# Row selection for the two directly picked tiles of graph 0: float32r parts and one-hots in place of three bfloat16 parts, with the scratch memory laid out again

A Trainium2 kernel in raw Bass, reviewed for correctness before it was run.

## The reference

~~~python
import numpy as np
import jax
import jax.numpy as jnp
def _softmax(x, axis=-1):
    return jax.nn.softmax(x, axis=axis)
def _gelu(x):
    return jax.nn.gelu(x, approximate=True)
def _silu(x):
    return jax.nn.silu(x)
def _sigmoid(x):
    return jax.nn.sigmoid(x)
def _layernorm(x, axis=-1, eps=1e-05):
    m = jnp.mean(x, axis=axis, keepdims=True)
    v = jnp.var(x, axis=axis, keepdims=True)
    return (x - m) / jnp.sqrt(v + eps)
def _scatter_add(tgt, idx, src, axis=0):
    return tgt.at[idx].add(src)
def _segment_sum(src, seg, n):
    return jax.ops.segment_sum(src, seg, n)
kernel_name = 'mk_adj_resnorm_d4_adj_r2_6f4469'
def setup_inputs(seed: int=0):
    np.random.seed(seed)
    _w = jnp.asarray
    def _rec_inputs():
        import jax
        import jax.numpy as jnp
        _gk = jax.random.key(seed)
        x = -0.0005146 + 1 * jax.random.normal(jax.random.fold_in(_gk, 1), (8, 1024, 128), jnp.float32)
        _a = jax.random.bernoulli(jax.random.fold_in(_gk, 2), 0.015625, (8, 1024, 1024))
        adj = _a.astype(jnp.int32)
        return (x, adj)
    x, adj = _rec_inputs()
    def _L0_gnn_setup():
        import jax, jax.numpy as jnp
        import numpy as np
        B, N, C, OUT, S = (4, 1024, 128, 128, 25)
        DENSITY = 0.008
        key = jax.random.key(seed)
        kA, kX, kW = jax.random.split(key, 3)
        A = jax.random.bernoulli(kA, DENSITY, (B, N, N)).astype(jnp.int32)
        X = jax.random.normal(kX, (B, N, C), dtype=jnp.float32)
        W = jax.random.normal(kW, (2 * C, OUT), dtype=jnp.float32) * np.float32(1.0 / np.sqrt(2 * C))
        b = jnp.zeros((OUT,), dtype=jnp.float32)
        return {'A': A, 'X': X, 'W': W, 'b': b}
    _L0_gnn_all = _L0_gnn_setup()
    _L0_gnn_in = {k: v for k, v in _L0_gnn_all.items() if k in ('W', 'b')}
    del _L0_gnn_all
    def _L1_gnn_setup():
        import jax, jax.numpy as jnp
        import numpy as np
        ALPHA = 0.2
        SCALE_ATT = 1.0
        NEG_MASK = -9000000000000000.0
        key = jax.random.key(seed)
        k1, k2, k3, k4 = jax.random.split(key, 4)
        B, N, Din, Dout = (32, 512, 128, 128)
        h = jax.random.normal(k1, (B, N, Din), dtype=jnp.float32)
        adj = jax.random.randint(k2, (B, N, N), 0, 2, dtype=jnp.int32)
        W = jax.random.normal(k3, (Dout, Din), dtype=jnp.float32) * (1.0 / np.sqrt(Din))
        b = jnp.zeros((Dout,), dtype=jnp.float32)
        a = jax.random.normal(k4, (2 * Dout,), dtype=jnp.float32) * 0.1
        return {'h': h, 'adj': adj, 'W': W, 'b': b, 'a': a}
    _L1_gnn_all = _L1_gnn_setup()
    _L1_gnn_in = {k: v for k, v in _L1_gnn_all.items() if k in ('W', 'b', 'a')}
    del _L1_gnn_all
    def _L2_gnn_setup():
        import jax, jax.numpy as jnp
        import numpy as np
        ALPHA = 0.2
        NEG_BIG = -9000000000000000.0
        key = jax.random.key(seed)
        k1, k2, k3, k4 = jax.random.split(key, 4)
        B, N, Fin, Fout = (16, 512, 128, 128)
        h = jax.random.normal(k1, (B, N, Fin), dtype=jnp.float32)
        adj = jax.random.randint(k2, (B, N, N), 0, 2, dtype=jnp.int32)
        def xavier(k, shape, gain=1.414):
            fan_in, fan_out = (shape[0], shape[1])
            bound = gain * np.sqrt(6.0 / (fan_in + fan_out))
            return jax.random.uniform(k, shape, jnp.float32, -bound, bound)
        W = xavier(k3, (Fin, Fout))
        a = xavier(k4, (2 * Fout, 1))
        return {'h': h, 'adj': adj, 'W': W, 'a': a}
    _L2_gnn_all = _L2_gnn_setup()
    _L2_gnn_in = {k: v for k, v in _L2_gnn_all.items() if k in ('W', 'a')}
    del _L2_gnn_all
    def _L3_gnn_setup():
        import jax, jax.numpy as jnp
        import numpy as np
        B, N, H = (64, 512, 128)
        NEG = -1000.0
        key = jax.random.key(seed)
        k = jax.random.split(key, 6)
        s = 1.0 / np.sqrt(H).astype(np.float32)
        return {'inputs': jax.random.normal(k[0], (B, N, H), dtype=jnp.float32), 'dep_adjs': jax.random.randint(k[1], (B, N, N), 0, 2, dtype=jnp.int32), 'att_W': jax.random.normal(k[2], (H, H), dtype=jnp.float32) * s, 'W0': jax.random.normal(k[3], (H, H), dtype=jnp.float32) * s, 'b0': jnp.zeros((H,), dtype=jnp.float32), 'W1': jax.random.normal(k[4], (H, H), dtype=jnp.float32) * s, 'b1': jnp.zeros((H,), dtype=jnp.float32)}
    _L3_gnn_all = _L3_gnn_setup()
    _L3_gnn_in = {k: v for k, v in _L3_gnn_all.items() if k in ('att_W', 'W0', 'b0', 'W1', 'b1')}
    del _L3_gnn_all
    return {'x': x, 'adj': adj, 'L0_gnn_W': _L0_gnn_in['W'], 'L0_gnn_b': _L0_gnn_in['b'], 'L1_gnn_W': _L1_gnn_in['W'], 'L1_gnn_b': _L1_gnn_in['b'], 'L1_gnn_a': _L1_gnn_in['a'], 'L2_gnn_W': _L2_gnn_in['W'], 'L2_gnn_a': _L2_gnn_in['a'], 'L3_gnn_att_W': _L3_gnn_in['att_W'], 'L3_gnn_W0': _L3_gnn_in['W0'], 'L3_gnn_b0': _L3_gnn_in['b0'], 'L3_gnn_W1': _L3_gnn_in['W1'], 'L3_gnn_b1': _L3_gnn_in['b1']}
def reference(x, adj, L0_gnn_W, L0_gnn_b, L1_gnn_W, L1_gnn_b, L1_gnn_a, L2_gnn_W, L2_gnn_a, L3_gnn_att_W, L3_gnn_W0, L3_gnn_b0, L3_gnn_W1, L3_gnn_b1):
    import jax
    import jax.numpy as jnp
    def _L0_gnn_ref(A, X, W, b):
        import jax, jax.numpy as jnp
        import numpy as np
        B, N, C, OUT, S = (4, 1024, 128, 128, 25)
        DENSITY = 0.008
        mask = A != 0
        neg_inf = jnp.float32(-jnp.inf)
        pri = -jnp.arange(N, dtype=jnp.float32)
        scores = jnp.where(mask, pri, neg_inf)
        vals, idx = jax.lax.top_k(scores, S)
        valid = vals > neg_inf
        feats = jax.vmap(lambda x, i: x[i])(X, idx)
        feats = jnp.where(valid[..., None], feats, neg_inf)
        agg = feats.max(axis=2)
        degree = mask.sum(axis=-1)
        agg = jnp.where((degree <= S)[..., None], jnp.maximum(agg, 0.0), agg)
        h = jnp.concatenate([X, agg], axis=-1)
        out = jax.nn.relu(jnp.einsum('bnf,fo->bno', h, W) + b)
        return out
    def _L1_gnn_ref(h, adj, W, b, a):
        import jax, jax.numpy as jnp
        import numpy as np
        ALPHA = 0.2
        SCALE_ATT = 1.0
        NEG_MASK = -9000000000000000.0
        z = jnp.einsum('bnd,od->bno', h, W) + b
        Dout = z.shape[-1]
        a1, a2 = (a[:Dout], a[Dout:])
        s1 = jnp.einsum('bnd,d->bn', z, a1)
        s2 = jnp.einsum('bnd,d->bn', z, a2)
        e = jax.nn.leaky_relu(s1[:, :, None] + s2[:, None, :], negative_slope=ALPHA)
        e = jnp.where(adj > 0, e, NEG_MASK) * SCALE_ATT
        attention = jax.nn.softmax(e, axis=-1)
        h_prime = jnp.einsum('bij,bjd->bid', attention, z)
        return jax.nn.elu(h_prime)
    def _L2_gnn_ref(h, adj, W, a):
        import jax, jax.numpy as jnp
        import numpy as np
        ALPHA = 0.2
        NEG_BIG = -9000000000000000.0
        Fout = W.shape[1]
        Wh = jnp.einsum('bnf,fo->bno', h, W)
        a1, a2 = (a[:Fout, 0], a[Fout:, 0])
        f1 = Wh @ a1
        f2 = Wh @ a2
        e = jax.nn.leaky_relu(f1[:, :, None] + f2[:, None, :], negative_slope=ALPHA)
        attention = jnp.where(adj > 0, e, jnp.float32(NEG_BIG))
        attention = jax.nn.softmax(attention, axis=2)
        h_prime = jnp.einsum('bij,bjo->bio', attention, Wh)
        return jax.nn.elu(h_prime)
    def _L3_gnn_ref(inputs, dep_adjs, att_W, W0, b0, W1, b1):
        import jax, jax.numpy as jnp
        import numpy as np
        B, N, H = (64, 512, 128)
        NEG = -1000.0
        mask = jnp.where(dep_adjs == 1, 0.0, NEG).astype(inputs.dtype)
        q = jnp.einsum('bnh,hk->bnk', inputs, att_W)
        score = jnp.einsum('bnk,bmk->bnm', q, inputs) / jnp.sqrt(jnp.asarray(H, inputs.dtype))
        att_adjs = jax.nn.softmax(score + mask, axis=-1)
        x = inputs
        for W, b in ((W0, b0), (W1, b1)):
            xw = jnp.einsum('bnh,hk->bnk', x, W) + b
            x = jnp.tanh(jnp.einsum('bnm,bmk->bnk', att_adjs, xw))
        return x
    x = _layernorm(x + _L0_gnn_ref(adj, x, L0_gnn_W, L0_gnn_b), axis=-1)
    x = _layernorm(x + _L1_gnn_ref(x, adj, L1_gnn_W, L1_gnn_b, L1_gnn_a), axis=-1)
    x = _layernorm(x + _L2_gnn_ref(x, adj, L2_gnn_W, L2_gnn_a), axis=-1)
    x = _layernorm(x + _L3_gnn_ref(x, adj, L3_gnn_att_W, L3_gnn_W0, L3_gnn_b0, L3_gnn_W1, L3_gnn_b1), axis=-1)
    return x
_drawn_inputs = setup_inputs
def setup_inputs(seed=0):
    import zlib
    import numpy as np
    out = dict(_drawn_inputs(seed))
    spreads = {'L0_gnn_b': (0.0, 0.1),
     'L1_gnn_b': (0.0, 0.1),
     'L3_gnn_b0': (0.0, 0.1),
     'L3_gnn_b1': (0.0, 0.1)}
    factors = {}
    for name, (base, spread) in spreads.items():
        noise = np.random.default_rng([zlib.crc32(name.encode()), seed]).standard_normal(out[name].shape)
        drawn = base * np.exp(spread * noise) if base else spread * noise
        out[name] = jnp.asarray(drawn.astype(out[name].dtype))
    for name, factor in factors.items():
        out[name] = (out[name] * factor).astype(out[name].dtype)
    return out
~~~

## The kernel before

This version passed the check below.

Parts that the change does not touch are left out, as marked.

~~~python
import concourse.bass as bass
from concourse import mybir
from contextlib import ExitStack
F32 = mybir.dt.float32
BF16 = mybir.dt.bfloat16
F16 = mybir.dt.float16
I32 = mybir.dt.int32
U32 = mybir.dt.uint32
U8 = mybir.dt.uint8
ALU = mybir.AluOpType
ACT = mybir.ActivationFunctionType
AX = mybir.AxisListType
P = 128
SAMPLES = 25
NEG_SLOPE = 0.2
EPS = 1e-5
GROUP = 4
TOP = 32
PARTS = 3
HALF = 4
RING = 4
LOWEST = -3.0e38
CHOSEN = (2, 3)
PICK = 4
PICKS = -(-SAMPLES // PICK)
RSQRT_GUESS = float(0x5f3759df)
class Signal:
    def __init__(self, ctx, nc, name, per, unit=1, ahead=0):
        self.sem = ctx.enter_context(nc.semaphore(name))
        self.per, self.unit, self.ahead = per, unit, ahead
    def at(self, b, k):
        return b * (self.per * self.unit) + (k + self.ahead) * self.unit
    def raised_by(self, instruction):
        return instruction.then_inc(self.sem, self.unit)
class Steps:
    def __init__(self, eng):
        self.settle = eng.drain
    def done(self, instruction):
        pass
    def link(self, instruction):
        self.settle()
FEED = {0: (1, 2), 1: (1, 3), 2: (2, 0), 3: (2, 1)}
SIDE = {"layer 0": [("keys", 1, 1)],
        "gat 1": [("members", 1, 1)],
        "gat 1 heads": [("keys", 1, 2)],
        "gat 2": [("members", 1, 2)],
        "gat 2 heads": [("keys", 1, 3), ("pool", 1, 0)],
        "attention": [("members", 1, 3), ("pool", 1, 1)],
        "steps": [("pool", 1, 2), ("keys", 2, 0), ("members", 2, 0), ("pool", 1, 3), ("pool", 1, 4),
                  ("pool", 1, 5)],
        "end": [("pool", 1, 6), ("pool", 1, 7)]}
def exists(b, ahead, graphs, in_loop):
    return in_loop or b + ahead < graphs
def build_graph_layers(nc, x, adj, w0, b0, w1, b1, a1, w2, a2, watt, w3a, b3a, w3b, b3b, out):
    B, N, C = x.shape
    T = N // P
    PAIRS = T // 2
    G = N // GROUP
    GP = P // GROUP
    LOOPED = B - 2
    assert C == P and T % RING == 0 and LOOPED % 2 == 0
    x_rows = x.rearrange("b n c -> (b n) c")
    x_tiles = x.rearrange("b (t p) c -> b p t c", p=P)
    out_tiles = out.rearrange("b (t p) c -> b p t c", p=P)
    adj_tiles = adj.rearrange("b (t p) m -> b t p m", p=P)
    with ExitStack() as ctx:
        def sb(name, shape, dt=F32):
            return ctx.enter_context(nc.sbuf_tensor(name, shape, dt))
        def ps(name, shape, dt=F32):
            return ctx.enter_context(nc.psum_tensor(name, shape, dt))
        def signal(name, per, unit=1, ahead=0):
            return Signal(ctx, nc, name, per, unit, ahead)
        ident = sb("ident", [P, P])
        ident_bf = sb("ident_bf", [P, P], BF16)
        ones = sb("ones", [P, P])
        pack_w = sb("pack_w", [P, GP], BF16)
        group_key = sb("group_key", [P, G])
        w0_sb = sb("w0_sb", [P, 2, P])
        bias_in = sb("bias_in", [PARTS, 4, 1, P])
        bias_parts = sb("bias_parts", [PARTS, 4, 1, P], BF16)
        ones_bf = sb("ones_bf", [PARTS, P], BF16)
        gat_w = [sb(f"gat_w{l}", [P, P]) for l in range(2)]
        gat_wt = [sb(f"gat_wt{l}", [P, P]) for l in range(2)]
        gat_a = [sb(f"gat_a{l}", [P, 2]) for l in range(2)]
        gat_srow = [sb(f"gat_srow{l}", [P, 2, P]) for l in range(2)]
        b1_row = sb("b1_row", [1, P])
        b1_col = sb("b1_col", [P, 1])
        score_bias = sb("score_bias", [P, 2])
        neg_score_bias = sb("neg_score_bias", [P, 2])
        watt_sb = sb("watt_sb", [P, P])
        w3_sb = [sb(f"w3_sb{l}", [P, P]) for l in range(2)]
        node_id_i = sb("node_id_i", [P, T], I32)
        node_id = sb("node_id", [P, T])
        ident_h = sb("ident_h", [P, P], F16)
        list_h = sb("list_h", [P, SAMPLES], F16)
        adj_in = sb("adj_in", [P, 2, N], I32)
        adj_bf = sb("adj_bf", [P, 2, N], BF16)
        adj_u8 = [sb(f"adj_u8{i}", [P, T, N], U8) for i in range(2)]
        adj_t = [sb(f"adj_t{i}", [P, T, N], BF16) for i in range(2)]
        degree = [sb(f"degree{i}", [P, T]) for i in range(2)]
        isolated = [sb(f"isolated{i}", [P, T]) for i in range(2)]
        connected = [sb(f"connected{i}", [P, T]) for i in range(2)]
        pool_floor = [sb(f"pool_floor{i}", [P, T]) for i in range(2)]
        keys = sb("keys", [P, 2, G])
        top_keys = sb("top_keys", [P, 2, TOP])
        top_int = sb("top_int", [P, 2, TOP], I32)
        top_base = sb("top_base", [P, 2, TOP], I32)
        top_bit = sb("top_bit", [P, GROUP, 2, TOP], I32)
        members = sb("members", [P, 2, GROUP, TOP])
        top_members = sb("top_members", [P, 2, TOP])
        missing = sb("missing", [P, 2, SAMPLES])
        row_base = sb("row_base", [P, 1])
        row_f = sb("row_f", [P, 2, SAMPLES])
        rows = sb("rows", [P, T, SAMPLES], U32)
        gathered = sb("gathered", [P, RING, SAMPLES * C])
        pooled = sb("pooled", [P, T, C])
        xs = [sb(f"xs{i}", [P, T, C]) for i in range(2)]
        xt = sb("xt", [P, N])
        row_gain = sb("row_gain", [P, N])
        queries = row_gain
        work = sb("work", [P, 3, N])
        relu_part = work[:, 0, :].rearrange("p (t c) -> p t c", t=T)
        exp_part = work[:, 1, :].rearrange("p (t c) -> p t c", t=T)
        probs_t = sb("probs_t", [P, T, N])
        pooled_t = probs_t[:, 0, :]
        x_parts = [probs_t[:, i, 0:N // 2].bitcast(BF16) for i in range(PARTS)]
        x_rest = probs_t[:, 3, :]
        id_row = [probs_t[:, i, N // 2:N // 2 + PICK * P // 2].bitcast(F16) for i in range(2)]
        best_t = probs_t[:, 2, N // 2:N // 2 + P]
        pick_max = probs_t[:, 3, 0:PICKS * P].rearrange("p (g n) -> p g n", g=PICKS)
        one_hot = [[probs_t[:, 4 + 2 * i + j // 4, j % 4 * 256:j % 4 * 256 + 256].bitcast(BF16) for j in range(T)]
                   for i in range(2)]
        bias_rest = work[0:PARTS, 2, 0:4 * P].rearrange("p (b a c) -> p b a c", b=4, a=1)
        bias_part = work[0:PARTS, 2, 4 * P:6 * P].bitcast(BF16).rearrange("p (b a c) -> p b a c", b=4, a=1)
        gat_arep = [work[:, 0, l * 2 * P:(l + 1) * 2 * P].rearrange("p (h c) -> p h c", h=2) for l in range(2)]
        b1_rep = work[:, 1, 0:P]
        group_key_i = row_gain[:, 0:G].bitcast(I32)
        values = sb("values", [P, T, C + 1])
        head = xt[:, :].rearrange("p (t c) -> p t c", t=T)
        iso_row = sb("iso_row", [1, N])
        x_sum = sb("x_sum", [P, 2])
        value_sum = sb("value_sum", [1, C + 1])
        n_nodes = sb("n_nodes", [1, 1])
        top_score = sb("top_score", [P, 2])
        recip_diag = sb("recip_diag", [P, 2, P])
        neg_top = sb("neg_top", [P, 1])
        crest = sb("crest", [P, 1])
        row_shift = sb("row_shift", [P, 1])
        col_shift = sb("col_shift", [P, 1])
        col_gap = sb("col_gap", [P, T])
        col_gain = sb("col_gain", [P, T])
        recip = sb("recip", [P, T])
        neg_max = sb("neg_max", [P, T])
        row_sum = sb("row_sum", [P, T])
        stats = sb("stats", [P, T, 6])
        moments = sb("moments", [P, T, 2])
        rstd = sb("rstd", [P, T])
        spread = sb("spread", [P, T])
        guess = sb("guess", [P, T], I32)
        error = sb("error", [P, T])
        offset = sb("offset", [P, T])
        turn = ps("turn", [P, T, P], BF16)
        packed = ps("packed", [P, 2, G])
        big = ps("big", [P, 4 * 512])
        side = ps("side", [P, N])
        low, high = big[:, 0:N], big[:, N:2 * N]
        low_t = low.rearrange("p (t c) -> p t c", t=T)
        high_t = high.rearrange("p (t c) -> p t c", t=T)
        heads = big[:, :].rearrange("p (t c) -> p t c", t=T)
        side_t = side[:, :].rearrange("p (t c) -> p t c", t=T)
# ... lines 171 to 173 left out
        x_split = ctx.enter_context(nc.semaphore("x_split"))
# ... lines 175 to 182 left out
        weights = ctx.enter_context(nc.semaphore("weights"))
        consts = ctx.enter_context(nc.semaphore("consts"))
        reps_ready = ctx.enter_context(nc.semaphore("reps_ready"))
        setup_psum = ctx.enter_context(nc.semaphore("setup_psum"))
        setup_done = ctx.enter_context(nc.semaphore("setup_done"))
# ... lines 188 to 198 left out
        gathers_begun = ctx.enter_context(nc.semaphore("gathers_begun"))
# ... lines 200 to 239 left out
        N_CONST = 8 + GROUP
        loads = [(w0_sb[:, :, :], w0.rearrange("(h p) o -> p h o", p=P)),
# ... lines 242 to 246 left out
                 (watt_sb[:, :], watt), (w3_sb[0][:, :], w3a), (w3_sb[1][:, :], w3b),
                 ] + [(bias_in[:, i, :, :], bias.rearrange("(a b c) -> a b c", a=1, b=1).to_broadcast([PARTS, 1, P]))
                      for i, bias in enumerate((b0, b1, b3a, b3b))]
        WEIGHTS_IN = 16 * len(loads)
        @block.sync
        def _(sp):
            def load_adj(b, t):
                if not (isinstance(b, int) and b == 0 and t < 2):
                    sp.wait_ge(adj_narrowed.sem, adj_narrowed.at(b, t - 1))
                adj_loaded[t % 2].raised_by(sp.dma_start(adj_in[:, t % 2, :], adj_tiles[b, t]))
# ... lines 257 to 323 left out
        def _(act):
# ... lines 325 to 335 left out
            def take_turned(b, slot, t):
                act.wait_ge(adj_turned.sem, adj_turned.at(b, t + 1))
                adj_t_ready.raised_by(nc.scalar.copy(adj_t[slot][:, :, t * P:(t + 1) * P], turn[:, :, :]))
            def feed(b, slot, layer, part, in_loop):
                ahead, pair = FEED[layer]
                if exists(b, ahead, B, in_loop):
# ... lines 342 to 448 left out
            for pair in range(3):
                first_feed(0, pair)
            act.wait_ge(setup_psum, 1)
            for l in range(2):
                nc.scalar.copy(gat_wt[l][:, :], side[:, l * P:(l + 1) * P])
# ... lines 454 to 456 left out
            nc.scalar.mul(neg_score_bias[:, 1:2], side[:, 256:257], 0.0).then_inc(setup_done, 1)
            act.wait_ge(setup_psum, 2)
            for l in range(2):
                last = nc.scalar.copy(gat_srow[l][:, :, :], high[:, l * 2 * P:(l + 1) * 2 * P].rearrange(
# ... lines 461 to 483 left out
        def _(pe):
# ... lines 485 to 527 left out
            def gat(b, slot, layer, in_loop):
# ... lines 529 to 562 left out
                for j in range(T):
                    pe.wait_ge(gat_probs.sem, gat_probs.at(b, l * T + j + 1))
                    for t in range(T):
                        last = nc.tensor.matmul(heads[:, t, 0:C + 1], probs_t[:, j, t * P:(t + 1) * P],
                                                values[:, j, :], start=False, stop=(j == T - 1),
                                                skip_group_check=True)
                        if j == T - 1 and t % 2 == 1:
                            gat_heads.raised_by(last)
                feed(b, slot, layer, in_loop)
            def graph(b, slot, in_loop):
                pe.wait_ge(x_loaded[slot].sem, x_loaded[slot].at(b, 2 - slot))
                if not (isinstance(b, int) and b == 0):
                    pe.wait_ge(att_tanh.sem, att_tanh.at(b, 0))
                turn_x(b, slot, 0)
# ... lines 577 to 610 left out
                def first_step(h, tiles):
                    for m in tiles:
                        last = nc.tensor.matmul(low[:, halves[h]], values[:, m, 0:C], probs_t[:, m, halves[h]],
                                                start=(m == 0), stop=(m == T - 1))
                    return last
                for t in range(T + 2):
# ... lines 617 to 627 left out
                    if t >= 2:
# ... lines 629 to 631 left out
                        for m in range(T):
                            last = nc.tensor.matmul(side_t[:, m, :], work[:, (t - 2) % 3, m * P:(m + 1) * P],
                                                    recip_diag[:, t % 2, :], start=True, stop=True)
                        att_turned.raised_by(last)
# ... lines 636 to 643 left out
                for t in range(T):
                    for m in range(T):
                        last = nc.tensor.matmul(low_t[:, t, :], probs_t[:, m, t * P:(t + 1) * P], values[:, m, 0:C],
                                                start=(m == 0), stop=(m == T - 1))
                    if t % HALF == HALF - 1:
                        att_heads.raised_by(last)
                feed(b, slot, 3, in_loop)
            pe.wait_ge(consts, N_CONST)
            pe.wait_ge(setup_done, 1)
            for pair in range(3):
                feed_pair(0, 0, pair)
            pe.wait_ge(weights, WEIGHTS_IN)
            pe.wait_ge(reps_ready, 1)
            for l in range(2):
                nc.tensor.transpose(side[:, l * P:(l + 1) * P], gat_w[l][:, :], ident[:, :])
            for h in range(2):
                last = nc.tensor.matmul(side[:, 256:257], b1_rep, gat_a[0][:, h:h + 1],
                                        start=(h == 0), stop=(h == 1))
            last.then_inc(setup_psum, 1)
            pe.wait_ge(setup_done, 2)
            for l in range(2):
                w = gat_w[0] if l == 0 else gat_wt[1]
                for h in range(2):
                    last = nc.tensor.matmul(high[:, (2 * l + h) * P:(2 * l + h + 1) * P], w[:, :],
                                            gat_arep[l][:, h, :], start=True, stop=True)
            last.then_inc(setup_psum, 1)
            pe.wait_ge(setup_done, 3)
            def pick_rows(i):
                def spread_ids(g):
                    if i or g >= 2:
                        pe.wait_ge(ids_ready.sem, ids_ready.at(i, g - 1))
                    for k in range(PICK * g, min(PICK * g + PICK, SAMPLES)):
                        last = nc.tensor.matmul(id_psum[(i + g) % 2][:, k % PICK * P:(k % PICK + 1) * P],
                                                list_h[:, k:k + 1].to_broadcast([P, P]), ident_h[:, :],
                                                start=True, stop=True)
                    ids_spread.raised_by(last)
                pe.wait_ge(list_ready.sem, list_ready.at(i, 1))
                spread_ids(0)
                spread_ids(1)
                for g in range(PICKS):
                    w = min(PICK, SAMPLES - PICK * g) * P
                    pe.wait_ge(one_hot_ready.sem, one_hot_ready.at(i, g + 1))
                    if i or g >= 2:
                        pe.wait_ge(pick_maxed.sem, pick_maxed.at(i, g - 1))
                    for j in range(T):
                        for part in range(PARTS):
                            last = nc.tensor.matmul(picked[(i + g) % 2][:, 0:w], x_parts[part][:, j * P:(j + 1) * P],
                                                    one_hot[(i + g) % 2][j][:, 0:w],
                                                    start=(j == 0 and part == 0),
                                                    stop=(j == T - 1 and part == PARTS - 1))
                    picked_ready.raised_by(last)
                    if g + 2 < PICKS:
                        spread_ids(g + 2)
                pe.wait_ge(best_ready.sem, best_ready.at(i, 1))
                best_turned.raised_by(nc.tensor.transpose(side[:, 0:P], best_t, ident[:, :]))
            feed_pair(0, 0, 3)
            pe.wait_ge(x_split, 1)
            for i in range(len(CHOSEN)):
                pick_rows(i)
                feed_pair(1, 1, i)
            pe.wait_ge(rows_pooled.sem, rows_pooled.at(0, CHOSEN[-1] + 1))
            with pe.Fori(0, LOOPED // 2) as two:
                graph(two * 2, 0, True)
                graph(two * 2 + 1, 1, True)
            for b in range(LOOPED, B):
                graph(b, b % 2, False)
        @block.vector
        def _(dve):
            steps = Steps(dve)
            done, settle, link = steps.done, steps.settle, steps.link
            def bc(ap, shape):
                return ap.to_broadcast(shape)
            def top_32(dst, src):
                for k in range(0, TOP, 8):
                    if k:
                        for i in range(2):
                            done(nc.vector.match_replace(out=src[i], in_to_replace=dst[:, i, k - 8:k],
                                                         in_values=src[i], imm_value=0.0))
                        settle()
                    for i in range(2):
                        done(nc.vector.max(dst[:, i, k:k + 8], src[i]))
                    settle()
            def find_keys(b, slot, pair):
                two = slice(2 * pair, 2 * pair + 2)
                dve.wait_ge(packed_ready.sem, packed_ready.at(b, pair + 1))
                nc.vector.tensor_scalar(isolated[slot][:, two], degree[slot][:, two], 0.0, None, ALU.is_equal)
                nc.vector.tensor_scalar(connected[slot][:, two], degree[slot][:, two], 0.0, None, ALU.is_gt)
                nc.vector.tensor_scalar(pool_floor[slot][:, two], degree[slot][:, two], float(SAMPLES), LOWEST,
                                        ALU.is_gt, ALU.mult)
# ... lines 733 to 739 left out
            def find_members(b, slot, pair):
                two = slice(2 * pair, 2 * pair + 2)
                link(nc.vector.tensor_copy(top_int[:, :, :], top_keys[:, :, :]))
                done(nc.vector.tensor_scalar(top_base[:, :, :], top_int[:, :, :], GROUP, 2,
                                             ALU.logical_shift_right, ALU.logical_shift_left))
# ... lines 745 to 748 left out
                for bit in range(GROUP):
                    done(nc.vector.scalar_tensor_tensor(out=members[:, :, bit, :], in0=top_base[:, :, :],
                                                        scalar=float(bit), in1=top_bit[:, bit, :, :],
                                                        op0=ALU.subtract, op1=ALU.mult))
                settle()
                top_32(top_members, [members[:, i, :, :].rearrange("p g k -> p (g k)") for i in range(2)])
                first = top_members[:, :, 0:SAMPLES]
                link(nc.vector.scalar_tensor_tensor(out=missing[:, :, :], in0=first, scalar=0.0,
                                                    in1=bc(top_members[:, :, 0:1], [P, 2, SAMPLES]),
                                                    op0=ALU.is_equal, op1=ALU.mult))
                link(nc.vector.tensor_tensor(row_f[:, :, :], missing[:, :, :], first, ALU.add))
                link(nc.vector.tensor_scalar(row_f[:, :, :], row_f[:, :, :], -1.0, float(N), ALU.mult, ALU.add))
                rows_ready.raised_by(nc.vector.tensor_scalar(rows[:, two, :], row_f[:, :, :], float(N - 1),
                                                             row_base[:, 0:1], ALU.min, ALU.add))
                if pair == PAIRS - 1:
                    dve.wait_ge(rows_ready.sem, rows_ready.at(b, PAIRS))
                    link(nc.vector.tensor_scalar(row_base[:, :], row_base[:, :], float(N), None, ALU.add))
            def pool_tile(b, slot, t):
                ring = rows_gathered[t % RING]
                skipped = sum(c % RING == t % RING and not (isinstance(b, int) and b == 0 and c > t)
                              for c in CHOSEN)
                dve.wait_ge(ring.sem, ring.at(b, (t // RING + 1 - skipped) * SAMPLES))
                if t == 0 and not (isinstance(b, int) and b == 0):
                    dve.wait_ge(pooled_turned.sem, pooled_turned.at(b, 0))
                link(nc.vector.tensor_reduce(
                    pooled[:, t, :], gathered[:, t % RING, :].rearrange("p (k c) -> p c k", k=SAMPLES), AX.X, ALU.max))
                rows_pooled.raised_by(nc.vector.tensor_scalar(
# ... lines 776 to 785 left out
            def layer_norm(slot):
# ... lines 787 to 789 left out
                settle()
                link(nc.vector.tensor_scalar(spread[:, :], moments[:, :, 1], EPS, None, ALU.add))
                link(nc.vector.tensor_scalar(guess[:, :], spread[:, :].bitcast(I32), 1, None,
                                             ALU.logical_shift_right))
                link(nc.vector.tensor_scalar(rstd[:, :].bitcast(I32), guess[:, :], -1.0, RSQRT_GUESS,
                                             ALU.mult, ALU.add))
                for _ in range(3):
                    link(nc.vector.tensor_tensor(error[:, :], rstd[:, :], rstd[:, :], ALU.mult))
                    link(nc.vector.scalar_tensor_tensor(out=error[:, :], in0=error[:, :], scalar=-0.5,
                                                        in1=spread[:, :], op0=ALU.mult, op1=ALU.mult))
                    link(nc.vector.scalar_tensor_tensor(out=rstd[:, :], in0=error[:, :], scalar=1.5,
                                                        in1=rstd[:, :], op0=ALU.add, op1=ALU.mult))
                norm_scale.raised_by(nc.vector.scalar_tensor_tensor(
                    out=offset[:, :], in0=moments[:, :, 0], scalar=-1.0, in1=rstd[:, :],
                    op0=ALU.mult, op1=ALU.mult))
                for t in range(T // 2):
                    last = nc.vector.tensor_scalar(xs[slot][:, t, :], xs[slot][:, t, :], moments[:, t, 0:1],
                                                   rstd[:, t:t + 1], ALU.subtract, ALU.mult)
                x_normed.raised_by(last)
            def gat(b, slot, layer, in_loop):
                side_work(b, slot, f"gat {layer}", in_loop)
                l = layer - 1
                dve.wait_ge(col_row_psum.sem, col_row_psum.at(b, layer))
                col_row_read.raised_by(nc.vector.tensor_reduce(top_score[:, 1:2], high, AX.X, ALU.max))
                dve.wait_ge(row_psum.sem, row_psum.at(b, layer))
                link(nc.vector.tensor_reduce(top_score[:, 0:1], low, AX.X, ALU.max))
                link(nc.vector.tensor_scalar(neg_top[:, :], top_score[:, 1:2], -1.0, neg_score_bias[:, l:l + 1],
                                             ALU.mult, ALU.add))
                dve.wait_ge(cols_psum.sem, cols_psum.at(b, layer))
                cols = side[:, 0:2 * T].rearrange("p (t h) -> p h t", h=2)
                done(nc.vector.tensor_scalar(col_gap[:, :], cols[:, 1, :], score_bias[:, l:l + 1], neg_top[:, 0:1],
# ... lines 821 to 825 left out
                shifts_ready.raised_by(nc.vector.tensor_scalar(col_shift[:, :], crest[:, :], NEG_SLOPE - 1.0, None,
                                                               ALU.mult))
                dve.wait_ge(row_gain_ready.sem, row_gain_ready.at(b, layer))
                for j in range(T):
                    gat_probs.raised_by(nc.vector.scalar_tensor_tensor(
                        out=probs_t[:, j, :], in0=row_gain[:, :], scalar=col_gain[:, j:j + 1],
                        in1=adj_t[slot][:, j, :], op0=ALU.max, op1=ALU.mult))
                side_work(b, slot, f"gat {layer} heads", in_loop)
                for t in range(0, T, 2):
                    dve.wait_ge(gat_heads.sem, gat_heads.at(b, (l * T + t) // 2 + 1))
                    gat_recip.raised_by(nc.vector.reciprocal(recip[:, t:t + 2], heads[:, t:t + 2, C]))
                for h in range(2):
                    tiles = slice(4 * h, 4 * h + 4)
                    dve.wait_ge(elu_ready.sem, elu_ready.at(b, 2 * l + h + 1))
                    link(nc.vector.scalar_tensor_tensor(out=xs[slot][:, tiles, :], in0=relu_part[:, tiles, :],
                                                        scalar=-1.0, in1=xs[slot][:, tiles, :],
                                                        op0=ALU.add, op1=ALU.add))
                    link(nc.vector.scalar_tensor_tensor(out=xs[slot][:, tiles, :], in0=exp_part[:, tiles, :],
                                                        scalar=1.0, in1=xs[slot][:, tiles, :],
                                                        op0=ALU.min, op1=ALU.add))
                    half_stats(slot, h)
                layer_norm(slot)
            def graph(b, slot, in_loop):
                flat = xs[slot][:, :, :].rearrange("p t c -> p (t c)")
                side_work(b, slot, "layer 0", in_loop)
                for h in range(2):
                    dve.wait_ge(sage_psum.sem, sage_psum.at(b, h + 1))
                    link(nc.vector.scalar_tensor_tensor(out=flat[:, halves[h]], in0=low[:, halves[h]], scalar=0.0,
                                                        in1=flat[:, halves[h]], op0=ALU.max, op1=ALU.add))
                    half_stats(slot, h)
# ... lines 856 to 859 left out
                for t in range(T + 1):
                    if t < T:
                        dve.wait_ge(logits_psum.sem, logits_psum.at(b, t + 1))
                        row_max.raised_by(nc.vector.tensor_reduce(neg_max[:, t:t + 1], (low, high)[t % 2], AX.X,
                                                                  ALU.max, negate=True))
                    if t >= 1:
                        dve.wait_ge(att_exp.sem, att_exp.at(b, t))
                        att_masked.raised_by(nc.vector.scalar_tensor_tensor(
                            out=work[:, (t - 1) % 3, :], in0=adj_u8[slot][:, t - 1, :],
                            scalar=isolated[slot][:, t - 1:t], in1=work[:, (t - 1) % 3, :],
                            op0=ALU.add, op1=ALU.mult, accum_out=row_sum[:, t - 1:t]))
                        settle()
                        link(nc.vector.reciprocal(recip[:, t - 1:t], row_sum[:, t - 1:t]))
                        if t >= 3:
                            dve.wait_ge(att_turned.sem, att_turned.at(b, t - 2))
                        diag_ready.raised_by(nc.vector.tensor_scalar(
                            recip_diag[:, (t + 1) % 2, :], ident[:, :], recip[:, t - 1:t], None, ALU.mult))
                side_work(b, slot, "steps", in_loop)
                for h in range(2):
                    dve.wait_ge(att_tanh.sem, att_tanh.at(b, 2 + h + 1))
                    link(nc.vector.tensor_tensor(
                        flat[:, halves[h]], flat[:, halves[h]],
                        head[:, HALF * h:HALF * h + HALF, :].rearrange("p t c -> p (t c)"), ALU.add))
# ... lines 883 to 885 left out
            x_normed.raised_by(nc.vector.memset(row_base[:, :], 0.0))
            dve.wait_ge(consts, N_CONST)
            settle()
            dve.wait_ge(setup_done, 1)
            for pair in range(2):
                find_keys(0, 0, pair)
                find_members(0, 0, pair)
            dve.wait_ge(weights, WEIGHTS_IN)
            for l in range(2):
                for h in range(2):
                    nc.vector.tensor_copy(gat_arep[l][:, h, :], bc(gat_a[l][:, h:h + 1], [P, P]))
            nc.vector.tensor_copy(b1_rep, bc(b1_col[:, 0:1], [P, P])).then_inc(reps_ready, 1)
            nc.vector.memset(ones_bf[:, :], 1.0)
            for k in range(PARTS):
                link(nc.vector.tensor_copy(bias_part, bias_in[:, :, :, :] if k == 0 else bias_rest))
                link(nc.vector.tensor_tensor(bias_rest, bias_in[:, :, :, :] if k == 0 else bias_rest, bias_part,
                                             ALU.subtract))
                if k == 0:
                    last = nc.vector.tensor_scalar(bias_parts[:, :, :, :], bias_part, ident[0:PARTS, 0:1], None,
                                                   ALU.mult)
                else:
                    last = nc.vector.scalar_tensor_tensor(
                        out=bias_parts[:, :, :, :], in0=bias_part, scalar=ident[0:PARTS, k:k + 1],
                        in1=bias_parts[:, :, :, :], op0=ALU.mult, op1=ALU.add)
                settle()
            def make_one_hot(i, g):
                w = min(PICK, SAMPLES - PICK * g) * P
                dve.wait_ge(ids_ready.sem, ids_ready.at(i, g + 1))
                if i or g >= 2:
                    dve.wait_ge(picked_ready.sem, picked_ready.at(i, g - 1))
                for j in range(T):
                    last = nc.vector.tensor_scalar(one_hot[(i + g) % 2][j][:, 0:w], id_row[(i + g) % 2][:, 0:w],
                                                   node_id[:, j:j + 1], None, ALU.is_equal)
                one_hot_ready.raised_by(last)
            def max_pick(i, g):
                n = min(PICK, SAMPLES - PICK * g)
                dve.wait_ge(picked_ready.sem, picked_ready.at(i, g + 1))
                pick_maxed.raised_by(nc.vector.tensor_reduce(
                    pick_max[:, g, :], picked[(i + g) % 2][:, 0:n * P].rearrange("p (k n) -> p n k", k=n),
                    AX.X, ALU.max))
            def pool_chosen(i, meanwhile):
                t = CHOSEN[i]
                if i:
                    dve.wait_ge(ids_spread.sem, ids_spread.at(i, 0))
                list_ready.raised_by(nc.vector.tensor_copy(list_h[:, :], rows[:, t, :]))
                for g in range(PICKS):
                    make_one_hot(i, g)
                    if g >= 1:
                        max_pick(i, g - 1)
                    for stage, b, k in meanwhile.get(g, []):
                        stage(b, b, k)
                max_pick(i, PICKS - 1)
                settle()
                best_ready.raised_by(nc.vector.tensor_reduce(
                    best_t, pick_max[:, :, :].rearrange("p g n -> p n g"), AX.X, ALU.max))
                dve.wait_ge(best_turned.sem, best_turned.at(i, 1))
                rows_pooled.raised_by(nc.vector.tensor_scalar(
                    pooled[:, t, :], side[:, 0:P], connected[0][:, t:t + 1], pool_floor[0][:, t:t + 1],
                    ALU.mult, ALU.max))
            find_keys(0, 0, 2)
            find_members(0, 0, 2)
            nc.vector.tensor_copy(node_id[:, :], node_id_i[:, :])
            nc.vector.tensor_copy(ident_h[:, :], ident[:, :])
            dve.wait_ge(x_loaded[0].sem, x_loaded[0].at(0, 2))
            x_flat = xs[0][:, :, :].rearrange("p t c -> p (t c)")
            for part in range(PARTS):
                rest = x_rest if part else x_flat
                link(nc.vector.tensor_copy(x_parts[part], rest))
                if part < PARTS - 1:
                    link(nc.vector.tensor_tensor(x_rest, rest, x_parts[part], ALU.subtract))
            dve.sem_inc(x_split, 1)
            pool_tile(0, 0, 0)
            pool_chosen(0, {3: [(pool_tile, 0, 1)], 5: [(find_keys, 0, 3)]})
            pool_chosen(1, {0: [(find_members, 0, 3)], 2: [(find_keys, 1, 0)], 4: [(find_members, 1, 0)]})
            for t in range(4, T):
                pool_tile(0, 0, t)
            dve.wait_ge(setup_done, 3)
            with dve.Fori(0, LOOPED // 2) as two:
                graph(two * 2, 0, True)
                graph(two * 2 + 1, 1, True)
            for b in range(LOOPED, B):
                graph(b, b % 2, False)
_INS = ['x', 'adj', 'L0_gnn_W', 'L0_gnn_b', 'L1_gnn_W', 'L1_gnn_b', 'L1_gnn_a', 'L2_gnn_W', 'L2_gnn_a',
        'L3_gnn_att_W', 'L3_gnn_W0', 'L3_gnn_b0', 'L3_gnn_W1', 'L3_gnn_b1']
def kernel(**inputs):
    import numpy as _np
    import concourse.bacc as _bacc
    from concourse import mybir as _mybir
    from concourse.bass_utils import run_bass_kernel_spmd as _run
    nc = _bacc.Bacc("TRN2", target_bir_lowering=False, num_devices=1)
    arrays, args = {}, []
    for name in _INS:
        a = _np.ascontiguousarray(inputs[name])
        arrays[f"in_{name}_dram"] = a
        args.append(nc.dram_tensor(f"in_{name}_dram", a.shape, _mybir.dt.from_np(a.dtype), kind="ExternalInput").ap())
    out = nc.dram_tensor("out_0_dram", inputs["x"].shape, _mybir.dt.float32, kind="ExternalOutput").ap()
    build_graph_layers(nc, *args, out)
    r = _run(nc, [arrays], core_ids=[0])
    return r.results[0]["out_0_dram"]
~~~

## The change

For tiles 2 and 3 of graph 0 the kernel picks neighbour rows with one-hot matmuls instead of gathers. The change splits x into two float32r parts, a rounded value and the remainder, so each group of picks needs 16 matmuls instead of 24. The float32r operands get tensors of their own, allocated and released just before `probs_t`, `work` and `row_gain`, so that they share those buffers' bytes. An added DVE wait keeps the larger one-hots off setup scratch that the PE still reads.

~~~diff
--- before.py
+++ after.py
@@ -6,8 +6,9 @@
 F16 = mybir.dt.float16
 I32 = mybir.dt.int32
 U32 = mybir.dt.uint32
 U8 = mybir.dt.uint8
+F32R = mybir.dt.float32r
 ALU = mybir.AluOpType
 ACT = mybir.ActivationFunctionType
 AX = mybir.AxisListType
 P = 128
@@ -16,8 +17,9 @@
 EPS = 1e-5
 GROUP = 4
 TOP = 32
 PARTS = 3
+X_PARTS = 2
 HALF = 4
 RING = 4
 LOWEST = -3.0e38
 CHOSEN = (2, 3)
@@ -92,8 +94,15 @@
         node_id_i = sb("node_id_i", [P, T], I32)
         node_id = sb("node_id", [P, T])
         ident_h = sb("ident_h", [P, P], F16)
         list_h = sb("list_h", [P, SAMPLES], F16)
+        with nc.sbuf_tensor("x_parts_r", [P, X_PARTS, N], F32R) as x_parts_r, \
+                nc.sbuf_tensor("pick_pad", [P, 2, N], F32) as _pad, \
+                nc.sbuf_tensor("one_hot_r", [P, T, N], F32R) as one_hot_r:
+            pass
+        probs_t = sb("probs_t", [P, T, N])
+        work = sb("work", [P, 3, N])
+        row_gain = sb("row_gain", [P, N])
         adj_in = sb("adj_in", [P, 2, N], I32)
         adj_bf = sb("adj_bf", [P, 2, N], BF16)
         adj_u8 = [sb(f"adj_u8{i}", [P, T, N], U8) for i in range(2)]
         adj_t = [sb(f"adj_t{i}", [P, T, N], BF16) for i in range(2)]
@@ -115,21 +124,17 @@
         gathered = sb("gathered", [P, RING, SAMPLES * C])
         pooled = sb("pooled", [P, T, C])
         xs = [sb(f"xs{i}", [P, T, C]) for i in range(2)]
         xt = sb("xt", [P, N])
-        row_gain = sb("row_gain", [P, N])
         queries = row_gain
-        work = sb("work", [P, 3, N])
         relu_part = work[:, 0, :].rearrange("p (t c) -> p t c", t=T)
         exp_part = work[:, 1, :].rearrange("p (t c) -> p t c", t=T)
-        probs_t = sb("probs_t", [P, T, N])
         pooled_t = probs_t[:, 0, :]
-        x_parts = [probs_t[:, i, 0:N // 2].bitcast(BF16) for i in range(PARTS)]
-        x_rest = probs_t[:, 3, :]
-        id_row = [probs_t[:, i, N // 2:N // 2 + PICK * P // 2].bitcast(F16) for i in range(2)]
+        x_parts = [x_parts_r[:, i, :] for i in range(X_PARTS)]
+        id_row = [probs_t[:, 2, i * 256:i * 256 + PICK * P // 2].bitcast(F16) for i in range(2)]
         best_t = probs_t[:, 2, N // 2:N // 2 + P]
         pick_max = probs_t[:, 3, 0:PICKS * P].rearrange("p (g n) -> p g n", g=PICKS)
-        one_hot = [[probs_t[:, 4 + 2 * i + j // 4, j % 4 * 256:j % 4 * 256 + 256].bitcast(BF16) for j in range(T)]
+        one_hot = [[one_hot_r[:, 4 * i + j // 2, j % 2 * 512:j % 2 * 512 + 512] for j in range(T)]
                    for i in range(2)]
         bias_rest = work[0:PARTS, 2, 0:4 * P].rearrange("p (b a c) -> p b a c", b=4, a=1)
         bias_part = work[0:PARTS, 2, 4 * P:6 * P].bitcast(BF16).rearrange("p (b a c) -> p b a c", b=4, a=1)
         gat_arep = [work[:, 0, l * 2 * P:(l + 1) * 2 * P].rearrange("p (h c) -> p h c", h=2) for l in range(2)]
@@ -685,13 +690,13 @@
                     pe.wait_ge(one_hot_ready.sem, one_hot_ready.at(i, g + 1))
                     if i or g >= 2:
                         pe.wait_ge(pick_maxed.sem, pick_maxed.at(i, g - 1))
                     for j in range(T):
-                        for part in range(PARTS):
+                        for part in range(X_PARTS):
                             last = nc.tensor.matmul(picked[(i + g) % 2][:, 0:w], x_parts[part][:, j * P:(j + 1) * P],
                                                     one_hot[(i + g) % 2][j][:, 0:w],
                                                     start=(j == 0 and part == 0),
-                                                    stop=(j == T - 1 and part == PARTS - 1))
+                                                    stop=(j == T - 1 and part == X_PARTS - 1))
                     picked_ready.raised_by(last)
                     if g + 2 < PICKS:
                         spread_ids(g + 2)
                 pe.wait_ge(best_ready.sem, best_ready.at(i, 1))
@@ -947,14 +952,12 @@
             nc.vector.tensor_copy(node_id[:, :], node_id_i[:, :])
             nc.vector.tensor_copy(ident_h[:, :], ident[:, :])
             dve.wait_ge(x_loaded[0].sem, x_loaded[0].at(0, 2))
             x_flat = xs[0][:, :, :].rearrange("p t c -> p (t c)")
-            for part in range(PARTS):
-                rest = x_rest if part else x_flat
-                link(nc.vector.tensor_copy(x_parts[part], rest))
-                if part < PARTS - 1:
-                    link(nc.vector.tensor_tensor(x_rest, rest, x_parts[part], ALU.subtract))
+            link(nc.vector.tensor_copy(x_parts[0], x_flat))
+            link(nc.vector.tensor_tensor(x_parts[1], x_flat, x_parts[0].bitcast(F32), ALU.subtract))
             dve.sem_inc(x_split, 1)
+            dve.wait_ge(setup_psum, 2)
             pool_tile(0, 0, 0)
             pool_chosen(0, {3: [(pool_tile, 0, 1)], 5: [(find_keys, 0, 3)]})
             pool_chosen(1, {0: [(find_members, 0, 3)], 2: [(find_keys, 1, 0)], 4: [(find_members, 1, 0)]})
             for t in range(4, T):
~~~

## The check

The check is the build for the chip, then a run in the instruction-level simulator with its race detector on. The run must end, and the outputs must be finite and agree with the reference within bounds. The ways it can end:

A. it passes
B. a data race: two accesses to the same memory (SBUF, PSUM or DRAM) that nothing orders, a PSUM bank conflict among them
C. a semaphore race: a wait that different increments can meet, or an increment or clear that is not ordered with a wait and can change what the wait sees
D. deadlock or hang: instructions wait on each other for ever, whether the build finds the cycle, the simulator stops, or the run times out
E. NaN or inf turns up in an output or on the way
F. wrong values: finite, but they differ from the reference by more than the check allows
G. a read of memory that was never written or still holds another tile's data, or an access out of bounds
H. the build refuses the kernel: no space, an operand or instruction that the hardware rules do not allow, or a check of the builder such as low-precision accumulation
I. the chip stops the program with an error

## The review, before the run

**Layout of the shared bytes.** The three scoped tensors take 8, 8 and 32 KiB per partition. They are released in reverse order, and `probs_t` (32 KiB), `work` (12 KiB) and `row_gain` (4 KiB) follow at once, 48 KiB in all.
- `x_parts_r` lies on `probs_t[:, 0:2]` and `pick_pad` on `probs_t[:, 2:4]`.
- `one_hot_r` rows 0–3 lie on `probs_t[:, 4:8]`, rows 4–6 on `work`, and row 7 on `row_gain`.
- All are 4-byte types with sizes in whole KiB, so the starts agree. Peak space does not grow.

**Scratch in the pad.** `id_row` takes columns 0:256 and 256:512 of `probs_t[:, 2]`, and `best_t` takes 512:640. `pick_max` takes 0:896 of row 3. None of these overlap each other, the parts or the one-hots. The old `x_rest`, which shared row 3, is gone.

**Least trusted place: `one_hot[1]` on `work` and `row_gain`.** Four setup users precede it.
- `gat_arep` (`work[:, 0]`) is read by the PE until the second `last.then_inc(setup_psum, 1)`.
- `b1_rep` (`work[:, 1]`) is read before the first.
- `bias_rest` and `bias_part` (`work[:, 2]`) belong to DVE alone and end in `settle()`.
- `group_key_i` (`row_gain`) feeds `group_key`. The conversion is not shown, but `find_keys` needs its result and DVE has passed `dve.wait_ge(setup_done, 1)`.

The first write to this half comes in `make_one_hot(0, 1)`. It follows the new `dve.wait_ge(setup_psum, 2)`, which covers the PE readers. Only the PE raises `setup_psum`, twice, so 2 has one meaning.

**Can the new wait hang?** To reach 2 the PE needs three `feed_pair` calls, `weights`, `reps_ready` and `setup_done` 2. DVE has already run `find_keys` for pairs 0–2 and raised `reps_ready`. ACT raises `setup_done` 2 after `setup_psum` 1. The PE waits for `x_split` only later, and DVE raises it before the new wait. There is no cycle.

**Reuse across picks.** DVE rewrites a one-hot half only after `picked_ready.at(i, g - 1)`, which the PE raises on the last matmul reading that half. With `(i + g) % 2` and seven groups, the second chosen tile starts on half 1. The `if i or g >= 2` waits cover that crossing. Signal counts do not change, because `picked_ready` is still raised once per group.

**Handover to the graph loop.** The PE enters `graph` after its picks and the `rows_pooled` wait. Writes to `pooled_t`, `row_gain`, `queries` and the ELU scratch depend on later PE products, so they follow all one-hot and part reads.

**x parts.** `link` drains DVE between the rounded copy and the subtraction, and again before `dve.sem_inc(x_split, 1)`. Both parts cover all 1024 columns, so no unwritten bytes are read. The last group has one pick, and writer, matmul and maximum all use 128 columns.

**Operand rules.** Both matmul operands are float32r, produced by DVE instructions whose output is float32r. The subtraction reads the first part through `bitcast(F32)`, so it sees the rounded bits. The stationary operand is 128×128. The moving operand is 512 or 128 columns, so the output stays within one 2 KiB bank, as the Trainium skill's PSUM page requires. The start flag is set only on the first of 16 matmuls and stop only on the last. What remains is whether the build accepts float32r DVE outputs and tensors used after their scope closes. Separate typed tensors look like the accepted way to meet a typed-producer rule.

**Numerics.** Each output column has a single 1.0, so the sum is the rounded part plus the rounded remainder. The remainder carries what the first rounding lost, leaving only a second-order error. Row ids up to 1023 are exact in fp16.

No ordering hole or wrong index remains. The residual risk is a build rule on float32r.

Chances: A 82%, B 5%, C 1%, D 2%, E 1%, F 2%, G 1%, H 5%, I 1%.

Forecast: A.

## The result

The version passed the check. It also gave the right result on a Trainium2 chip.

## An earlier try

An earlier version of this change read memory that it had not written, or went out of bounds:

~~~text
RuntimeError: Attempt to read data for sbuf tensor probs_t (id: 37) accessed memory that's potentially conflicting with
  - x_parts_r (line 98, 
~~~

From that version to this one:

~~~diff
--- before.py
+++ after.py
@@ -948,19 +948,19 @@
                     pooled[:, t, :], side[:, 0:P], connected[0][:, t:t + 1], pool_floor[0][:, t:t + 1],
                     ALU.mult, ALU.max))
             find_keys(0, 0, 2)
             find_members(0, 0, 2)
             nc.vector.tensor_copy(node_id[:, :], node_id_i[:, :])
             nc.vector.tensor_copy(ident_h[:, :], ident[:, :])
             dve.wait_ge(x_loaded[0].sem, x_loaded[0].at(0, 2))
             x_flat = xs[0][:, :, :].rearrange("p t c -> p (t c)")
             link(nc.vector.tensor_copy(x_parts[0], x_flat))
-            link(nc.vector.tensor_tensor(x_parts[1], x_flat, probs_t[:, 0, :], ALU.subtract))
+            link(nc.vector.tensor_tensor(x_parts[1], x_flat, x_parts[0].bitcast(F32), ALU.subtract))
             dve.sem_inc(x_split, 1)
             dve.wait_ge(setup_psum, 2)
             pool_tile(0, 0, 0)
             pool_chosen(0, {3: [(pool_tile, 0, 1)], 5: [(find_keys, 0, 3)]})
             pool_chosen(1, {0: [(find_members, 0, 3)], 2: [(find_keys, 1, 0)], 4: [(find_members, 1, 0)]})
             for t in range(4, T):
                 pool_tile(0, 0, t)
             dve.wait_ge(setup_done, 3)
             with dve.Fori(0, LOOPED // 2) as two:
~~~

## Why

**The read-back of the first part is the place the runs decide.** `x_parts_r` and `probs_t` share bytes, because the scoped tensors are released before `probs_t` is allocated. The earlier try computed the remainder with `probs_t[:, 0, :]` as its second input. Those are the bytes that `tensor_copy(x_parts[0], x_flat)` had just written through `x_parts_r`. The tool refused: "Attempt to read data for sbuf tensor probs_t (id: 37) accessed memory that's potentially conflicting with" `x_parts_r`.

The shown difference between the two versions is that operand, now `x_parts[0].bitcast(F32)`. It names the same bytes through the tensor that wrote them, and only changes the type. Sharing the bytes was therefore acceptable, and reading one tensor's data through the other's name was not.

**The other shared bytes can be read under the same rule.**
- The float32r parts and one-hots are written by DVE and read by the PE through `x_parts_r` and `one_hot_r`.
- `best_t` and `pick_max` are written and read as `probs_t`. The printed reads of `id_row` also go through `probs_t`; its writer is left out above.
- These three lie in rows 2 and 3, under `pick_pad`, which nothing printed writes. With the old `id_row` columns, `probs_t[:, i, N // 2:...]` for rows 0 and 1, `id_row` would have landed inside the widened parts (not run).
- In the graph loop, the printed GAT code writes `probs_t[:, j, :]` before the PE reads it.

**Setup scratch under `one_hot[1]`.** Half 1 is `one_hot_r` rows 4 to 7, which lie on `work` and `row_gain`. The first write to it is `make_one_hot(0, 1)`, since `(0 + 1) % 2` is 1. The PE reads `gat_arep` until its second `last.then_inc(setup_psum, 1)`, and `dve.wait_ge(setup_psum, 2)` stands before any one-hot. The PE raises `setup_psum` without needing `x_split` or anything that DVE does after this wait, so no cycle closes.

The wait may not be the only order. `make_one_hot` also waits for `ids_ready`, and the PE spreads the ids only after the setup matmuls in its own program. The instruction that raises `ids_ready` is left out above, and no run drops the wait, so whether the wait is necessary is not settled.

**Reuse of the halves.** `dve.wait_ge(picked_ready.sem, picked_ready.at(i, g - 1))` keeps DVE from rewriting a half before the matmuls two groups earlier have read it. The first tile's seventh group uses half 0, `(i + g) % 2` starts the second tile on half 1, and `if i or g >= 2` applies the wait from its first group. `picked_ready` still rises once per group, now after 16 matmuls instead of 24.

**Shapes and numbers.** A one-hot needs `PICK * P`, or 512, columns. The index `4 * i + j // 2` with `j % 2 * 512` gives eight distinct slots in each half. Each output column selects one row of x, as a rounded part plus a remainder. The subtraction sees the stored first part, so the remainder, before its own conversion to float32r, holds what the first conversion dropped. The check and the chip run show this accuracy suffices. The rounding width of float32r, and how far two parts stay within the bounds, are not measured here.

## On a chip

The chip gave the right result in the run reported, which covers the float32r conversion and the matmuls for that run's inputs. A right result alone does not prove the order, because accesses that nothing orders may happen to fall in the right order. For DVE reading its own fresh output, the Trainium skill's "VectorE: DVE Perf Modes" page reports stale reads between consecutive ops with no semaphore, and says the per-op pipeline flush does not make such a read safe; here the code's explicit `drain` in `link` separates the copy from the subtraction.

## The review in hindsight

The forecast was right. The byte layout of the three scoped tensors, the order of setup readers before `make_one_hot(0, 1)` and the absence of a cycle around the new wait were worked out mostly from printed lines; the review itself marked the `group_key_i` conversion as not shown, and the body of `feed_pair` is left out too.

There is one real gap. The review says of the subtraction that it "reads the first part through `bitcast(F32)`, so it sees the rounded bits". It treats the operand as a matter of value and type only. It never asked through which tensor name shared bytes are read after another name has written them. The earlier try failed on exactly that, with `probs_t[:, 0, :]` naming the same bytes. The review's layout list already put `x_parts_r` on `probs_t[:, 0:2]`, so a check of each read against the name of its last writer was within reach. It gave G 1% without such a check, and placed the residual risk on build rules, for float32r outputs and for tensors used after their scope closes.

It also called the half on `work` and `row_gain` the least trusted place and credited the added wait. It did not notice that `ids_ready` probably gives a second order through the PE.

## What to carry to other kernels

When two tensors are made to share bytes, check more than order: list each read and confirm that the last write to those bytes went through the same tensor. The earlier try was refused for reading through `probs_t` what `x_parts_r` had written, and a bitcast view of the writing tensor was accepted. When scratch grows onto a new buffer, list that buffer's earlier readers and writers on every engine, find the wait that puts the first new write after them, and check that what raises it does not need the waiter's later work.
